# A change to a kernel

A Trainium2 kernel in Tile. Each change is traced through the code before it is run; then its result is given, and at the end why.

## The inputs

From the reference program:

~~~python
kernel_name = 'mk_decoder_preln_d2_seqx_r4_004f61'
~~~

The reference program's inputs, by name, type and shape:

~~~text
x: float32 [32, 100, 256]
ctx_768: float32 [32, 361, 192]
mask_BxS2_bk0: bool [32, 361]
mask_1x1xSxS2_bk0: bool [1, 1, 100, 361]
L0_attn_w_qkv: float32 [256, 768]
L0_attn_w_proj: float32 [256, 256]
L0_xattn_ln_x_g: float32 [192]
L0_xattn_ln_x_b: float32 [192]
L0_xattn_ln_l_g: float32 [256]
L0_xattn_ln_l_b: float32 [256]
L0_xattn_qn_g: float32 [64]
L0_xattn_kn_g: float32 [64]
L0_xattn_Wq: float32 [256, 256]
L0_xattn_Wkv: float32 [512, 192]
L0_xattn_Wlkv: float32 [512, 256]
L0_xattn_Wo: float32 [256, 256]
L0_xattn_bo: float32 [256]
L0_ffn_in_proj_w: float32 [768, 256]
L0_ffn_in_proj_b: float32 [768]
L0_ffn_out_proj_w: float32 [256, 256]
L0_ffn_out_proj_b: float32 [256]
L0_ffn_gate_w: float32 [8, 256]
L0_ffn_gate_b: float32 [8]
L0_ffn_expert_w: float32 [8, 256, 256]
L0_ffn_expert_b: float32 [8, 256]
L0_ffn_ln1_w: float32 [256]
L0_ffn_ln1_b: float32 [256]
L0_ffn_ln2_w: float32 [256]
L0_ffn_ln2_b: float32 [256]
L1_attn_wq: float32 [256, 256]
L1_attn_bq: float32 [256]
L1_attn_wk: float32 [256, 256]
L1_attn_bk: float32 [256]
L1_attn_wv: float32 [256, 256]
L1_attn_bv: float32 [256]
L1_attn_wo: float32 [256, 256]
L1_attn_bo: float32 [256]
L1_attn_w1: float32 [16, 256]
L1_attn_b1: float32 [256]
L1_attn_w2: float32 [256, 16]
L1_attn_b2: float32 [16]
L1_attn_hadamard: float32 [8, 8]
L1_attn_rot: float32 [16, 8, 3]
L1_xattn_ln_gamma: float32 [256]
L1_xattn_ln_beta: float32 [256]
L1_xattn_Wq: float32 [256, 1024]
L1_xattn_Wkv: float32 [192, 2048]
L1_xattn_Wo: float32 [1024, 256]
L1_xattn_bo: float32 [256]
L1_ffn_shared_w1: float32 [1024, 256]
L1_ffn_shared_w2: float32 [256, 1024]
L1_ffn_experts_w1: float32 [8, 1024, 256]
L1_ffn_experts_w2: float32 [8, 256, 1024]
L1_ffn_gate_w: float32 [8, 256]
~~~

## The kernel

This version passes the check below. Parts that the changes do not touch are left out, as marked.

~~~python
from contextlib import ExitStack
import numpy as np
import concourse.bass as bass
import concourse.tile as tile
from concourse import mybir
from concourse.masks import make_identity
from concourse._compat import with_exitstack
F32 = mybir.dt.float32
U8 = mybir.dt.uint8
U32 = mybir.dt.uint32
I32 = mybir.dt.int32
AF = mybir.ActivationFunctionType
ALU = mybir.AluOpType
AX = mybir.AxisListType
P = 128
B, T, D = 32, 100, 256
S2, DC = 361, 192
G = 4
NG = B // G
GT = G * T
H = 16
XH = 4
E = 8
HID = 1024
NTOK = B * T
# ... lines 26 to 31 stand in the diff
ROWS = [
    ("x0_bo", 256), ("f0_bv", 256), ("f0_bo", 256), ("f0_ln1w", 256), ("f0_ln1b", 256),
    ("f0_ln2w", 256), ("f0_ln2b", 256), ("f0_gb", 8), ("a1_bo", 256),
    ("x1_bo", 256), ("iota", 8),
]
COLS = [
    ("x0_xg", 2), ("x0_xb", 2), ("x0_lg", 2), ("x0_lb", 2), ("x0_qg", 1), ("x0_kg", 1),
    ("f0_bq", 2), ("f0_bk", 2), ("a1_bq", 2), ("a1_bk", 2), ("a1_bv", 2), ("a1_b1", 2), ("x1_g", 2),
    ("x1_b", 2), ("even", 1), ("odd", 1),
]
def places(names):
    at, out = 0, {}
    for name, n in names:
        out[name] = (at, at + n)
        at += n
    return out, at
ROW_AT, N_ROWS = places(ROWS)
COL_AT, N_COLS = places(COLS)
@with_exitstack
def kernel_body(ctx: ExitStack, tc: tile.TileContext, io: dict, out: bass.AP):
    nc = tc.nc
    const = ctx.enter_context(tc.tile_pool(name="const", bufs=1))
    small = ctx.enter_context(tc.tile_pool(name="small", bufs=3))
    dram = ctx.enter_context(tc.tile_pool(name="dram", bufs=1, space=bass.MemoryType.DRAM))
    psum = {}
    def share_psum(**bufs):
        for name in list(psum)[::-1]:
            psum.pop(name)[0].__exit__(None, None, None)
        for name, n in bufs.items():
            cm = tc.tile_pool(name=name, bufs=n, space=bass.MemoryType.PSUM)
            psum[name] = cm, cm.__enter__()
# ... lines 63 to 65 left out
    def mm_tile():
        return psum["mm"][1].tile([P, 512], F32, tag="mm", name="mm")
# ... lines 68 to 75 left out
    early_cm = tc.tile_pool(name="early", bufs=1)
    early = early_cm.__enter__()
    norms_cm = tc.tile_pool(name="norms", bufs=3)
    norms = norms_cm.__enter__()
    rows = early.tile([P, N_ROWS], F32, name="rows")
    cols = early.tile([P, N_COLS], F32, name="cols")
    causal = early.tile([T, T], F32, name="causal")
    def row(name, n=T):
        a, b = ROW_AT[name]
        return rows[:n, a:b]
# ... lines 86 to 88 left out
    def bc(ap, axis, n):
        ap = ap.unsqueeze(axis)
        shape = list(ap.shape)
        shape[axis] = n
        return ap.to_broadcast(shape)
# ... lines 94 to 100 left out
    def evac_affine(dst, src, scale=None, bias=None):
# ... lines 102 to 107 left out
        elif scale is None:
            nc.vector.tensor_scalar(dst, src, bias, None, ALU.add)
        elif bias is None:
# ... lines 111 to 113 left out
    def stats(src, n, np_=T, twice=False, tag=""):
        st = small.tile([P, G, 6], F32, tag="st", name="st")
        mv = norms.tile([P, G, 2], F32, tag="mv" + tag, name="mv")
        va = small.tile([P, G], F32, tag="va", name="va")
# ... lines 118 to 129 left out
    def centered(dst, src, n, mv_rs, np_=T):
        mv, rs = mv_rs
        for i in range(n):
            nc.vector.tensor_scalar(
                dst[:, i, :], src[:, i, :], mv[:np_, i, 0:1], rs[:np_, i : i + 1],
                ALU.subtract, ALU.mult,
# ... lines 136 to 158 left out
    def in_order(more=mybir.EngineType.Pool):
        e = mybir.EngineType
        return tc.manual_schedule(engines={e.PE, e.DVE, e.Activation, more})
    xpool_cm = tc.tile_pool(name="xp", bufs=1)
    xpool = xpool_cm.__enter__()
    xrows = [xpool.tile([T, G, ROW], F32, tag=f"x{g}", name=f"x{g}") for g in range(NG)]
    xs = [x[:, :, :D] for x in xrows]
# ... lines 166 to 168 left out
    def open_weights(n, bufs=1):
        side = ("left", "right")[n % 2]
        cm = tc.tile_pool(name=f"w{n}", bufs=bufs, side=side)
        wt_open[n] = cm
        return cm.__enter__()
    def close_weights(n):
        wt_open.pop(n).__exit__(None, None, None)
# ... lines 176 to 188 left out
    nc.scalar.dma_start(rows, io["rows"].to_broadcast([P, N_ROWS]))
    a0_wo = weight(w0, "a0_wo", D, D)
    for g in range(1, NG):
        load_x(g)
    def heads_attention(pool, w, wo, bias, norm, turn, res, fill):
        qTs, kTs, vas, sms, exs, eTs, backs, oTs, turned_ = {}, {}, {}, {}, {}, {}, {}, {}, {}
        def queries_or_keys(g, m):
# ... lines 196 to 204 left out
            if m < 2:
                for e, keep in enumerate((col("even"), col("odd"))):
# ... lines 207 to 212 left out
                    elif bias is None:
# ... lines 214 to 218 left out
            elif bias is None:
# ... lines 220 to 230 left out
        def values(s):
# ... lines 232 to 244 left out
            else:
                nc.vector.tensor_tensor(
                    v3[:, :, 0:16], p3, row(bias[2]).rearrange("p (h d) -> p h d", d=16), ALU.add
# ... lines 248 to 262 left out
        def masked(s, hf, ps):
            sm = pool.tile([T, 8, T], F32, tag="s", name="s", bufs=3)
            nc.vector.tensor_tensor(
                sm.rearrange("p (r j) k -> p r j k", r=2),
                ps[:T, :, :GT].rearrange("p r (j k) -> p r j k", k=T),
                bc(bc(causal, 1, 4), 1, 2), ALU.add,
            )
            sms[s, hf] = sm
        def lowered(s, hf):
            sm = sms[s, hf]
            nmx = small.tile([T, 8], F32, tag="nmx", name="nmx")
            nc.vector.tensor_reduce(nmx, sm, AX.X, ALU.max, negate=True)
            nc.gpsimd.tensor_tensor(sm, sm, bc(nmx, 2, T), ALU.add)
# ... lines 276 to 308 left out
        def divided(s):
# ... lines 310 to 315 left out
            rc = small.tile([T, H], F32, tag="rc", name="rc")
            nc.vector.reciprocal(rc, p3[:, :, 16])
            o = pool.tile([T, H, 16], F32, tag="o", name="o")
            nc.vector.tensor_tensor(o, p3[:, :, 0:16], bc(rc, 2, 16), ALU.mult)
# ... lines 320 to 337 left out
        with in_order():
# ... lines 339 to 351 left out
            for s in range(B + 1 + fill.steps):
                g, i = s // G + 1, s % G
                more = s + 1 < B
# ... lines 355 to 357 left out
                if g < NG:
# ... lines 359 to 362 left out
                if i >= 2 and g + 1 < NG:
                    norm(g + 1, i - 2)
                fill(s, 0)
                if more:
                    lowered(s + 1, 0)
                if 1 <= s <= B:
# ... lines 369 to 371 left out
                if s < B:
                    turn_weights(s)
                fill(s, 1)
# ... lines 375 to 377 left out
                if 1 <= s <= B:
# ... lines 379 to 381 left out
                if s < B:
                    sums(s)
                fill(s, 2)
                if 1 <= s <= B:
# ... lines 386 to 388 left out
                if i == 3 and g + 1 < NG:
                    norm(g + 1, 2)
                fill(s, 3)
# ... lines 392 to 399 left out
    with tc.tile_pool(name="a0", bufs=2) as pool:
        xns = {}
        def norm(g, part):
            if part == 0:
                xns[g] = stats(xs[g], G, tag="n")
            elif part == 1:
# ... lines 406 to 415 left out
        def fill(s, part):
            pass
        fill.steps = 0
        heads_attention(pool, a0_w, a0_wo, None, norm, turn_group, res, fill)
# ... lines 420 to 429 left out
    with tc.tile_pool(name="x0", bufs=2) as pool, tc.tile_pool(name="x0p", bufs=1) as fixed:
        cbuf, kbuf, mbuf = [], [], []
        for n in range(2):
            cb = fixed.tile([P, 3, DC], F32, tag=f"cb{n}", name=f"cb{n}")
            nc.gpsimd.memset(cb[96:128, 2, :], 0.0)
            cbuf.append(cb)
            mb = fixed.tile([T, NK], F32, tag=f"mb{n}", name=f"mb{n}")
            nc.gpsimd.memset(mb[:, S2:], 0.0)
            mbuf.append(mb)
        for n in range(3):
            kb = fixed.tile([P, 5, D], F32, tag=f"kb{n}", name=f"kb{n}")
            nc.gpsimd.memset(kb[96:128, 2:5, :], 0.0)
            kbuf.append(kb)
        gains = fixed.tile([P, 1], F32, name="gains")
# ... lines 444 to 547 left out
        def roots(b):
            ss = small.tile([P, 5 * XH], F32, tag="ss", name="ss")
            nc.vector.tensor_reduce(
                ss, kns[b].rearrange("p k (h d) -> p (k h) d", d=64), AX.X, ALU.add
            )
            rt = small.tile([P, 5 * XH], F32, tag="rt", name="rt")
# ... lines 554 to 557 left out
        def keys_normed(b):
            rn = small.tile([P, 5 * XH], F32, tag="rn", name="rn")
# ... lines 560 to 562 left out
            nc.gpsimd.tensor_tensor(
                kn_.rearrange("p k (h d) -> p (k h) d", d=64),
                kbs.pop(b).rearrange("p k (h d) -> p (k h) d", d=64), bc(rn, 2, 64), ALU.mult,
# ... lines 566 to 597 left out
        def scores(b, c):
            if c == 0:
                exs[b] = (
                    pool.tile([T, XH, NK], F32, tag="ex", name="ex"),
                    small.tile([T, XH], F32, tag="sm4", name="sm4"),
# ... lines 603 to 613 left out
            nmx = small.tile([T, 2], F32, tag="nmx", name="nmx")
# ... lines 615 to 625 left out
        def divided(b):
            ex, sm = exs[b]
            rc = small.tile([T, XH], F32, tag="rc4", name="rc4")
            nc.vector.reciprocal(rc, sm)
            nc.gpsimd.tensor_tensor(ex, ex, bc(rc, 2, NK), ALU.mult)
# ... lines 631 to 661 left out
        def output(b):
# ... lines 663 to 670 left out
            nc.gpsimd.tensor_tensor(xi, xi, row("x0_bo"), ALU.add)
        lns, lnTs = {}, {}
        def at(b, f, *args):
            if 0 <= b < B:
                f(b, *args)
        with in_order():
# ... lines 677 to 684 left out
            for n in range(-4, B + 1):
# ... lines 686 to 704 left out
                if (n + 5) % G >= 2 and g + 1 < NG:
# ... lines 706 to 709 left out
                if (n + 4) % G == 3 and g < NG:
                    lnTs[g] = latents_turned(lns.pop(g))
                at(n, sums)
    def top2(pool, val, n, iota8, np_=T):
        top = small.tile([P, G, 8], F32, tag="top", name="top")
        idx = small.tile([P, G, 8], U32, tag="idx", name="idx")
        idf = small.tile([P, G, 2], F32, tag="idf", name="idf")
        hot = small.tile([P, 2, G, 8], F32, tag="hot", name="hot")
# ... lines 718 to 721 left out
        for k in range(2):
            nc.vector.tensor_tensor(
                hot[:np_, k, :n, :], bc(iota8[:np_], 1, n),
                idf[:np_, :n, k : k + 1].to_broadcast([np_, n, 8]), ALU.is_equal,
            )
        return top, hot
# ... lines 728 to 745 left out
    with tc.tile_pool(name="f0", bufs=2) as pool:
        xls = {}
        xrs = {}
        def norm(g, part):
# ... lines 750 to 752 left out
            if part == 1:
# ... lines 754 to 758 left out
                nc.gpsimd.tensor_tensor(xr, xl, bc(rope[:, 0, :], 1, G), ALU.mult)
# ... lines 760 to 764 left out
            nc.gpsimd.tensor_tensor(
                xw2[:, :, :, e], xl2[:, :, :, 1 - e], bc(sn2[:, :, e], 1, G), ALU.mult
# ... lines 767 to 780 left out
        def rows_of(g, part):
            xl = xls[g]
            if part == 0:
                nc.gpsimd.tensor_tensor(xl, xl, bc(row("f0_bo"), 1, G), ALU.add)
            elif part == 1:
                parts[g] = stats(xl, G, tag="r")
            else:
                x1 = pool.tile([T, G, D], F32, tag="x1", name="x1")
                centered(x1, xl, G, parts[g])
                nc.gpsimd.tensor_tensor(x1, x1, bc(row("f0_ln1w"), 1, G), ALU.mult)
                nc.gpsimd.tensor_tensor(x1, x1, bc(row("f0_ln1b"), 1, G), ALU.add)
                x1s[g] = x1
                xls.pop(g)
        def gating(g, part):
            if part == 0:
                x1T = pool.tile([P, 2, GT], F32, tag="x1T", name="x1T")
                transposed(x1T, x1s[g], tiles=mm_tile)
                pg = mm_tile()
                for i in range(G):
                    project(
                        pg[:T, i * E : (i + 1) * E],
                        [x1T[:, c, i * T : (i + 1) * T] for c in range(2)],
                        [f0_wg[:, c, :] for c in range(2)],
                    )
                lg = small.tile([T, G, E], F32, tag="lg", name="lg")
                nc.vector.tensor_tensor(
                    lg, pg[:T, : G * E].rearrange("p (g e) -> p g e", e=E),
                    bc(row("f0_gb"), 1, G), ALU.add,
                )
                nmx = small.tile([T, G], F32, tag="nmg", name="nmg")
                nc.vector.tensor_reduce(nmx, lg, AX.X, ALU.max, negate=True)
                nc.vector.tensor_tensor(lg, lg, bc(nmx, 2, E), ALU.add)
                nc.scalar.activation(lg, lg, AF.Exp)
                x1Ts[g], parts[g] = x1T, lg
                return
            lg = parts.pop(g)
            sm = small.tile([T, G], F32, tag="smg", name="smg")
            nc.vector.tensor_reduce(sm, lg, AX.X, ALU.add)
            nc.vector.reciprocal(sm, sm)
            gt = small.tile([T, G, E], F32, tag="gt", name="gt")
            nc.vector.tensor_tensor(gt, lg, bc(sm, 2, E), ALU.mult)
            _, hot = top2(pool, gt, G, row("iota", P))
            wt = small.tile([T, G, E], F32, tag="wt", name="wt")
            nc.vector.tensor_tensor(wt, hot[:T, 0], hot[:T, 1], ALU.add)
            nc.vector.tensor_tensor(wt, wt, gt, ALU.mult)
            wts[g] = [wt]
        def gates_turned(g):
# ... lines 828 to 834 left out
            wtT = small.tile([E, GT], F32, tag="wtT", name="wtT", bufs=2)
            evac(wtT, pw[:E, :GT])
            wts[g].append(wtT)
# ... lines 838 to 859 left out
        def end(g, part):
            if part == 0:
                parts[g, "end"] = stats(x1s[g], G, tag="e")
                return
            yo = pool.tile([T, G, D], F32, tag="yo", name="yo", bufs=1)
            centered(yo, x1s.pop(g), G, parts.pop((g, "end")))
            nc.gpsimd.tensor_tensor(yo, yo, bc(row("f0_ln2w"), 1, G), ALU.mult)
            nc.gpsimd.tensor_tensor(yo, yo, bc(row("f0_ln2b"), 1, G), ALU.add)
            nc.gpsimd.tensor_tensor(xs[g], xs[g], yo, ALU.add)
        def fill(s, part):
            g, i = s // G, s % G
            if 1 <= g <= NG:
                for at, f, *args in (
                    (3, rows_of, 0), (4, rows_of, 1), (6, rows_of, 2), (9, gating, 0),
                    (11, gating, 1), (13, gates_turned),
# ... lines 875 to 877 left out
            if 3 <= g and i == 0 and part % 2 == 1:
                end(g - 3, part // 2)
            if 2 <= g <= NG + 1:
# ... lines 881 to 884 left out
        fill.steps = 2 * G
        heads_attention(
            pool, f0_w, f0_wo, ("f0_bq", "f0_bk", "f0_bv"), norm, turn_group, res, fill
# ... lines 888 to 904 left out
    with tc.tile_pool(name="a1", bufs=2) as pool, tc.tile_pool(name="a1p", bufs=1) as fixed:
        cs = fixed.tile([P, 2, 16], F32, name="cs")
        for k, shift in enumerate((np.pi / 2, 0.0)):
            a = fixed.tile([P, 16], F32, tag=f"ang{k}", name=f"ang{k}")
            t = fixed.tile([P, 16], F32, tag=f"turns{k}", name=f"turns{k}")
            nc.vector.tensor_scalar(a, a1_rot, 0.5, float(shift), ALU.mult, ALU.add)
            nc.vector.tensor_scalar(
                t, a, float(1 / (2 * np.pi)), 12582912.0, ALU.mult, ALU.add
            )
            nc.vector.tensor_scalar(
                t, t, 12582912.0, float(-2 * np.pi), ALU.subtract, ALU.mult
# ... lines 916 to 919 left out
        w2h = fixed.tile([P, 2, 32], F32, name="w2h")
# ... lines 921 to 929 left out
        b2h = fixed.tile([P, 1], F32, name="b2h")
        nc.vector.tensor_copy(b2h, ps[:, :1])
        xns, xTs, qks, vms, mos = {}, {}, {}, {}, {}
        def project_group(g, part):
            if part == 0:
                xns[g] = stats(xs[g], G, tag="n")
            elif part == 1:
# ... lines 937 to 939 left out
            elif part < 4:
# ... lines 941 to 950 left out
            elif part < 8:
# ... lines 952 to 963 left out
            elif part == 8:
                xm = pool.tile([P, 2, G], F32, tag="xm", name="xm")
                nc.vector.tensor_reduce(
                    xm, xTs[g].rearrange("p c (i t) -> p c i t", t=T), AX.X, ALU.add
                )
                vms[g] = xm
            elif part == 9:
# ... lines 971 to 984 left out
                own = pool.tile([P, 2, G, 32], F32, tag="own", name="own")
                nc.gpsimd.tensor_tensor(own, bc(vm, 3, 32), bc(a1_sel, 2, G), ALU.mult)
                vms[g] = own
            else:
                own = vms.pop(g)
                ps = mm_tile()
                project(
                    ps[:, :D], [own[:, c].rearrange("p i h -> p (i h)") for c in range(2)],
# ... lines 993 to 997 left out
        def first(g, m, i):
# ... lines 999 to 1065 left out
        def attend(g, part):
            if part == 0:
                qq, pk = sums_.pop((g, 0)), sums_.pop((g, 1))
                ext = pool.tile([P, 3], F32, tag="ext", name="ext")
                nc.vector.tensor_reduce(ext[:, 0:1], pk, AX.X, ALU.min)
                nc.vector.tensor_reduce(ext[:, 1:2], pk, AX.X, ALU.max)
                zero = pool.tile([P, T], F32, tag="zero", name="zero")
                nc.vector.tensor_scalar(zero, pk, 0.0, None, ALU.mult)
                nc.vector.tensor_reduce(ext[:, 2:3], zero, AX.X, ALU.add)
# ... lines 1075 to 1097 left out
            if part == 2:
                nc.gpsimd.tensor_tensor(xs[g], xs[g], bc(row("a1_bo"), 1, G), ALU.add)
# ... lines 1100 to 1111 left out
        }
        with in_order():
            for part in range(11):
                project_group(0, part)
            for n in range(16 * NG + 12):
                g, at = n // 16, n % 16
                if n >= 4 and n - 4 < 16 * NG:
                    second((n - 4) // 16, (n - 4) % 16 // 4, n % 4)
                if g < NG:
                    first(g, at // 4, n % 4)
                for back, f, *args in around[at]:
                    if 0 <= g + back < NG and not (f is rotated and (g + back, *args) not in ys):
                        f(g + back, *args)
    share_psum(sc=2, mm=3, po=1)
    close_weights(3)
    w5 = open_weights(5)
    def load_expert(e):
        w1 = w5.tile([P, 2, HID], F32, tag="w1", name="w1")
        nc.scalar.dma_start(w1, io["f1_w1"][e].rearrange("(c p) n -> p c n", p=P))
        w2 = w5.tile([P, 8, D], F32, tag="w2", name="w2")
        nc.scalar.dma_start(w2, io["f1_w2"][e].rearrange("(c p) n -> p c n", p=P))
        return w1, w2
    loaded = load_expert(0)
# ... lines 1135 to 1144 stand in the diff
        if part == 0:
            gated[g] = stats(xs[g], G, tag="n")
        elif part == 1:
            centered(xs[g], xs[g], G, gated[g])
            nc.sync.dma_start(
                xn_dram[g * GT : (g + 1) * GT, :].rearrange("(i t) d -> t i d", t=T), xs[g]
            )
        elif part == 2:
            gT = pool.tile([P, 2, GT], F32, tag="lnT", name="gT", bufs=1)
            transposed(gT, xs[g], tiles=mm_tile)
            gated[g] = gT
        elif part == 3:
            pg = mm_tile()
            for i in range(G):
                project(
                    pg[:T, i * E : (i + 1) * E],
                    [gated[g][:, c, i * T : (i + 1) * T] for c in range(2)],
                    [wg[:, c, :] for c in range(2)],
                )
            lg = small.tile([T, G, E], F32, tag="lg", name="lg")
            nc.vector.tensor_copy(lg, pg[:T, : G * E].rearrange("p (g e) -> p g e", e=E))
            top, hots = top2(pool, lg, G, row("iota", P))
# ... lines 1167 to 1181 stand in the diff
            g1 = small.tile([T, G], F32, tag="g1", name="g1")
            nc.vector.tensor_tensor(g1, df, g0, ALU.mult)
            gates = xrows[g][:, :, D : D + E]
# ... lines 1185 to 1190 stand in the diff
        def context(b):
            cT = pool.tile([P, 2, S2], F32, tag="cT", name="cT", bufs=3)
            nc.sync.dma_start(cT[:, 0, :], io["ctxT"][b, 0:P])
            for e in range(2):
# ... lines 1195 to 1208 stand in the diff
        nc.gpsimd.tensor_copy(m32, m8)
        some = fixed.tile([T, 2], F32, name="some")
        nc.vector.tensor_reduce(some[:, 0:1], m32, AX.X, ALU.max)
        nc.vector.reciprocal(some[:, 1:2], some[:, 0:1])
        valid = fixed.tile([T, 1], F32, name="valid")
        nc.vector.tensor_tensor(valid, some[:, 0:1], some[:, 1:2], ALU.mult)
        def normed(g):
            xn = pool.tile([T, G, D], F32, tag="xn", name="xn", bufs=1)
            layernorm(xn, xs[g], G, twice=True)
            return xn
        def turned(ln):
            lnT = pool.tile([P, 2, GT], F32, tag="lnT", name="lnT", bufs=1)
            transposed(lnT, ln, "x1_g", "x1_b")
            return lnT
        def queries(qT, lnT, m):
            ps = mm_tile()
            project(
                ps[:, :GT], [x1_wq[:, k, m * P : (m + 1) * P] for k in range(2)],
                [lnT[:, k, :] for k in range(2)],
            )
            nc.scalar.mul(qT[:, m, :], ps[:, :GT], -0.125)
        def query_tile():
            return pool.tile([P, 8, GT], F32, tag="qT", name="qT")
# ... lines 1232 to 1277 left out
        def scores(u, c, ex, sm):
# ... lines 1279 to 1289 left out
            nmx = small.tile([T, 2], F32, tag="nmx", name="nmx")
# ... lines 1291 to 1299 left out
        def divided(ex, sm):
            rc = small.tile([T, 4], F32, tag="rc4", name="rc4")
            nc.vector.reciprocal(rc, sm)
            nc.gpsimd.tensor_tensor(ex, ex, bc(rc, 2, S2), ALU.mult)
# ... lines 1304 to 1332 left out
        def finish(b, oT):
# ... lines 1334 to 1339 left out
            nc.gpsimd.tensor_tensor(xi, xi, row("x1_bo"), ALU.add)
            nc.sync.dma_start(x_dram[b * T : (b + 1) * T, :], xi)
        def weight_tiles():
            return (
                pool.tile([T, 4, S2], F32, tag="ex", name="ex", bufs=3),
                small.tile([T, 4], F32, tag="sm4", name="sm4"),
# ... lines 1346 to 1348 left out
        NU = 4 * B
        qTs, kTs, vbs, exs, eTs, oTs = {}, {}, {}, {}, {}, {}
        with tc.manual_schedule(engines={mybir.EngineType.PE}):
# ... lines 1352 to 1364 left out
            for n in range(NU + 1):
                g, at = n // 16, n % 16
                if g + 1 < NG:
# ... lines 1368 to 1373 left out
                        queries(qTs[g + 1], lnT, at - 8)
                if n % 4 == 0 and n // 4 + 2 < B:
                    cTs[n // 4 + 2] = context(n // 4 + 2)
                if n + 2 < NU:
                    kTs[n + 2] = keys(n + 2)
                if n + 1 < NU:
                    exs[n + 1] = weight_tiles()
                    scores(n + 1, 0, *exs[n + 1])
                v = n + 2 - n % 2
                if v < NU:
                    if n % 2 == 0:
                        vbs[v // 2] = value_tile()
                    values(vbs[v // 2], v, n % 2 == 1)
                if n + 1 < NU:
                    scores(n + 1, 1, *exs[n + 1])
                if n < NU:
                    eTs[n] = turn_weights(exs.pop(n)[0])
                if n + 1 < NU:
                    divided(*exs[n + 1])
                if n % 4 == 1 and n > 4:
                    finish(n // 4 - 1, oTs.pop(n // 4 - 1))
                if n >= 1:
                    u = n - 1
# ... lines 1397 to 1404 stand in the diff
    wx1_pool = wx1_cm.__enter__()
    wx1 = wx1_pool.tile([P, E, 2, HID], F32, name="wx1")
    fixed_cm = tc.tile_pool(name="f1r", bufs=1, side="right")
    fixed = fixed_cm.__enter__()
    w1s, w2s = loaded
    ti = fixed.tile([P, TILES], I32, name="ti")
    nc.gpsimd.iota(ti, pattern=[[1, TILES]], base=0, channel_multiplier=0)
    iota_f = fixed.tile([P, TILES], F32, name="iota_f")
    nc.gpsimd.tensor_copy(iota_f, ti)
# ... lines 1414 to 1430 stand in the diff
        NB = -(-NCH // 4)
        NHB = -(-NCH // 2)
        def rows_of(n):
            cn = min(4, NCH - 4 * n)
            xn = pool.tile([P, 4, D], F32, tag="xn", name="xn")
            nc.sync.dma_start(
                xn[:, :cn, :],
                xn_dram[512 * n : 512 * n + cn * P, :].rearrange("(c p) d -> p c d", p=P),
            )
            xns_[n] = xn
        def rows_turned(n):
            cn = min(4, NCH - 4 * n)
            xn = xns_.pop(n)
            xT = pool.tile([P, 2, 512], F32, tag="xT", name="xT")
            for c in range(2):
                pt = mm_tile()
                for i in range(cn):
                    nc.tensor.transpose(
                        pt[:, i * P : (i + 1) * P], xn[:, i, c * P : (c + 1) * P], ident
                    )
                evac(xT[:, c, : cn * P], pt[:, : cn * P])
            xTs_[n] = xT
        def chunks(h):
# ... lines 1454 to 1465 left out
            project(
                ps[:, :nt], [w1s[:, c, m * P : (m + 1) * P] for c in range(2)],
                [xTs_[h // 2][:, c, h % 2 * 256 : h % 2 * 256 + nt] for c in range(2)],
            )
            hT = pool.tile([P, 256], F32, tag="hT", name="hT", bufs=4)
            nc.scalar.activation(hT[:, :nt], ps[:, :nt], AF.Silu)
            hTs[h, m] = hT
        def added(h, m):
            if m == 0:
                held[h] = sc_tile()
            hT = hTs.pop((h, m))
            for i in range(len(chunks(h))):
                nc.tensor.matmul(
                    held[h][:, i, :D], hT[:, i * P : (i + 1) * P], w2s[:, m, :],
                    start=(m == 0), stop=(m == 7),
                )
            if m == 7:
                n = len(chunks(h))
                ps, acc = held.pop(h), accs[h]
                nc.vector.tensor_tensor(acc[:, :n, :], acc[:, :n, :], ps[:, :n, :D], ALU.add)
        def store(h):
            n = len(chunks(h))
            nc.sync.dma_start(
# ... lines 1489 to 1556 stand in the diff
            sum_rows(h)
        gating(pool, NG - 1, 1)
        rows_of(1)
        rows_turned(0)
        units = [(h, m) for h in range(NHB) for m in range(8)]
        for n in range(len(units) + 2):
            if n < len(units):
                h, m = units[n]
                if m == 2 and 0 < h < E + 1:
                    nc.sync.dma_start(
                        wx1[:, h - 1], io["f1_w1"][h].rearrange("(c p) n -> p c n", p=P)
                    )
                if m == 4 and h % 2 == 1 and h // 2 + 1 < NB:
                    rows_turned(h // 2 + 1)
                    if h // 2 + 2 < NB:
                        rows_of(h // 2 + 2)
                hidden(h, m)
            if n >= 2:
                added(*units[n - 2])
            if n >= 8 and n % 8 == 4:
# ... lines 1577 to 1590 stand in the diff
    early_cm.__exit__(None, None, None)
# ... lines 1592 to 1613 stand in the diff
                nc.tensor.transpose(
                    pt[:, c * P : (c + 1) * P], xgs[t][:, c * P : (c + 1) * P], ident
                )
            xT = pool.tile([P, 2, P], F32, tag="xgT", name="xgT")
            nc.vector.tensor_copy(xT.rearrange("p c t -> p (c t)"), pt[:, : 2 * P])
            xgTs[t] = xT
            experts_[t] = nc.tensor.value_load(number[0:1, t : t + 1], min_val=0, max_val=E - 1)
        def first(t):
            e, xT = experts_[t], xgTs.pop(t)
            ps = sc_tile()
            for n in range(2):
                project(
                    ps[:, n, :], [xT[:, c, :] for c in range(2)],
                    [wx1[:, bass.ds(e, 1), c, n * 512 : (n + 1) * 512] for c in range(2)],
                )
            h = pool.tile([P, HID], F32, tag="h", name="h")
            nc.scalar.activation(h, ps.rearrange("p a b -> p (a b)"), AF.Silu)
            hgTs[t] = h
        def hidden_turned(t):
            h = hgTs[t]
            hT = pool.tile([P, 8, P], F32, tag="hgT", name="hgT")
            for n in range(2):
                pt = mm_tile()
# ... lines 1637 to 1641 left out
                dst = hT[:, 4 * n : 4 * n + 4, :].rearrange("p m t -> p (m t)")
                if n == 0:
                    nc.scalar.copy(dst, pt)
                else:
                    nc.vector.tensor_copy(dst, pt)
            hgTs[t] = hT
        def second(t):
            e, hT, xg = experts_.pop(t), hgTs.pop(t), xgs.pop(t)
            po = po_tile()
            project(
                po[:, :D], [hT[:, m, :] for m in range(8)],
                [wx2[:, bass.ds(e, 1), m, :] for m in range(8)],
            )
            g = pool.tile([P, 1], F32, tag="gx", name="gx")
            ge = pool.tile([P, E], F32, tag="ge", name="ge")
            nc.vector.tensor_tensor(ge, xg[:, D : D + E], onehot[:, t, :], ALU.mult)
            nc.vector.tensor_reduce(g, ge, AX.X, ALU.add)
            y = pool.tile([P, D], F32, tag="y", name="y", bufs=3)
            nc.vector.tensor_scalar(y, po[:, :D], g, None, ALU.mult)
            nc.gpsimd.indirect_dma_start(
                acc_dram[:, :],
                bass.IndirectOffsetOnAxis(
                    ap=xg[:, D + E : ROW].bitcast(U32), axis=0
# ... lines 1665 to 1672 stand in the diff
            if t + 2 < TILES:
                turned(t + 2)
            if t >= 0:
                hidden_turned(t)
            if 0 <= t + 1 < TILES:
                first(t + 1)
            if t >= 0:
                second(t)
# ... lines 1681 to 1686 stand in the diff
    share_psum()
def _columns(v, p=P):
    c = np.zeros((P, v.size // p), v.dtype)
    c[:p] = v.reshape(-1, p).T
    return c
def _split(v):
    return np.stack([v[:P], np.tile(v[P:], 2)], axis=1)
def _by_rows(w):
    return w.reshape(2, 4, 32, -1).transpose(1, 0, 2, 3).reshape(w.shape)
def _layout(a):
    f = np.float32
    pos = np.arange(T, dtype=f)[:, None]
    inv = (f(1.0) / f(10000.0) ** (np.arange(0, 16, 2, dtype=f) / f(16))).astype(f)
    ang = pos * inv[None, :]
    cos = np.tile(np.repeat(np.cos(ang), 2, axis=1), (1, H))
    sin = np.tile(np.repeat(np.sin(ang), 2, axis=1) * np.tile([-1.0, 1.0], 8), (1, H))
    rope = np.stack([cos, sin], axis=1).astype(f)
    causal = np.where(np.tril(np.ones((T, T), bool)), 0.0, -1e30).astype(f)
    even = ((np.arange(P) // 16) % 2 == 0).astype(f)
    row = {
        "x0_bo": a["L0_xattn_bo"], "f0_bv": a["L0_ffn_in_proj_b"][512:],
        "f0_bo": a["L0_ffn_out_proj_b"], "f0_ln1w": a["L0_ffn_ln1_w"],
        "f0_ln1b": a["L0_ffn_ln1_b"], "f0_ln2w": a["L0_ffn_ln2_w"], "f0_ln2b": a["L0_ffn_ln2_b"],
        "f0_gb": a["L0_ffn_gate_b"], "a1_bo": a["L1_attn_bo"],
        "x1_bo": a["L1_xattn_bo"], "iota": np.arange(8, dtype=f),
# ... lines 1712 to 1729 left out
    rot = np.repeat(rot.transpose(1, 0, 2).reshape(4, 16), 32, axis=0)
# ... lines 1731 to 1741 left out
    return {
# ... lines 1743 to 1745 left out
        "rows": np.concatenate([row[n] for n, _ in ROWS])[None, :],
        "cols": np.concatenate([col[n] for n, _ in COLS], axis=1),
# ... lines 1748 to 1757 left out
        "a1_w": np.concatenate([a["L1_attn_wq"], a["L1_attn_wk"], a["L1_attn_wv"]], axis=1),
# ... lines 1759 to 1770 left out
def kernel(**inputs):
# ... lines 1772 to 1781 left out
    out = nc.dram_tensor("out_x", (NTOK, D), F32, kind="ExternalOutput").ap()
# ... lines 1783 to 1785 left out
    return r.results[0]["out_x"].reshape(B, T, D)
~~~

## The check

Each version is built for the chip and then run in the instruction-level simulator with its race detector on. The run must end, and the outputs must be finite and agree with the reference within bounds. A version can fail by a data race, a semaphore race, a deadlock, NaN or inf, wrong values, a read of memory that it has not written, or a refusal by the build. The simulator fills memory that was never written with NaN and refuses most reads of bytes that still belong to an earlier tile. Tile gives a tile its slot at its first write; tiles of one tag take their slots in the order in which the code first writes them, while other ready work may be reordered; a deadlock over slots is found when the kernel is built.

## Change 1, to the kernel above

~~~diff
--- before.py
+++ after.py
@@ -26,6 +26,7 @@
 NCH = NTOK // 128
 TILES = (2 * NTOK + E * 127) // 128
 ROW = D + E + 1
+RG = NTOK + P
 BIG = 3.0e38
 EPS = 1e-5
 CCH = [(0, 128), (128, 128), (256, 105)]
@@ -1135,10 +1136,18 @@
     x_dram = dram.tile([NTOK, D], F32, name="x_dram")
     xn_dram = dram.tile([NTOK, D], F32, name="xn_dram")
     acc_dram = dram.tile([NTOK + P, D], F32, name="acc_dram")
-    sorted_dram = dram.tile([TILES * P, ROW], F32, name="sorted_dram")
+    sorted_dram = dram.tile([E * RG + P, ROW], F32, name="sorted_dram")
     wg = early.tile([P, 2, E], F32, name="f1_wg")
     nc.scalar.dma_start(wg, io["f1_wg"].rearrange("(c p) n -> p c n", p=P))
-    hot = early.tile([T, 2, B, E], F32, name="hot1")
+    pos = w5.tile([T, 2, B], U32, name="pos1")
+    base = w5.tile([P, E], F32, name="base1")
+    nc.vector.tensor_scalar(base, row("iota", P), float(RG), None, ALU.mult)
+    before = w5.tile([T, 2, P], F32, name="before")
+    nc.gpsimd.memset(before, 1.0)
+    nc.gpsimd.affine_select(
+        before[:, 0, :], before[:, 0, :], pattern=[[1, P]], compare_op=ALU.is_gt,
+        fill=0.0, base=0, channel_multiplier=-1,
+    )
     gated = {}
     def gating(pool, g, part):
         own = slice(g * G, (g + 1) * G)
@@ -1167,15 +1176,21 @@
             df = small.tile([T, G], F32, tag="df", name="df")
             nc.vector.tensor_tensor(df, top[:T, :, 1], top[:T, :, 0], ALU.subtract)
             nc.scalar.activation(df, df, AF.Exp)
-            for k in range(2):
-                nc.gpsimd.tensor_copy(hot[:, k, own, :], hots[:T, k])
+            hs = w5.tile([T, G, E], F32, tag="hs", name="hs", bufs=2)
+            hc = w5.tile([T, G + 1, E], F32, tag="hc", name="hc", bufs=2)
+            nc.vector.tensor_tensor(hs, hots[:T, 0], hots[:T, 1], ALU.add)
+            nc.gpsimd.memset(hc[:, 0], 0.0)
+            for i in range(G):
+                nc.gpsimd.tensor_tensor(hc[:, i + 1], hc[:, i], hs[:, i], ALU.add)
+            hh = w5.tile([T, 2, G, E], F32, tag="hh", name="hh", bufs=2)
+            nc.gpsimd.tensor_copy(hh, hots[:T])
             nc.gpsimd.iota(
                 xrows[g][:, :, D + E : ROW].bitcast(I32), pattern=[[T, G], [0, 1]],
                 base=g * GT, channel_multiplier=1,
             )
-            gated[g] = df, hots
-        else:
-            df, hots = gated.pop(g)
+            gated[g] = df, hots, hs, hc, hh
+        elif part == 4:
+            df, hots, hs, hc, hh = gated[g]
             g0 = small.tile([T, G], F32, tag="g0", name="g0")
             nc.vector.tensor_scalar_add(g0, df, 1.0)
             nc.vector.reciprocal(g0, g0)
@@ -1185,6 +1200,38 @@
             nc.vector.tensor_tensor(gates, hots[:T, 0], bc(g0, 2, E), ALU.mult)
             nc.vector.tensor_tensor(hots[:T, 1], hots[:T, 1], bc(g1, 2, E), ALU.mult)
             nc.vector.tensor_tensor(gates, gates, hots[:T, 1], ALU.add)
+            pl = mm_tile()
+            n = G * E
+            nc.tensor.matmul(
+                pl[:, :n], before[:, 0, :], hs.rearrange("p i e -> p (i e)"),
+                start=True, stop=False,
+            )
+            nc.tensor.matmul(
+                pl[:, :n], before[:, 1, :], hc[:, :G].rearrange("p i e -> p (i e)"),
+                start=False, stop=True,
+            )
+            nc.tensor.matmul(
+                pl[:, n : n + E], before[:, 1, :], hc[:, G], start=True, stop=True
+            )
+            at = w5.tile([T, G, E], F32, tag="at", name="at", bufs=2)
+            nc.vector.tensor_tensor(
+                at, pl[:T, :n].rearrange("p (i e) -> p i e", e=E), bc(base[:T], 1, G), ALU.add
+            )
+            nc.vector.tensor_tensor(base, base, pl[:, n : n + E], ALU.add)
+            gated[g] = at, hh
+        else:
+            at, hh = gated.pop(g)
+            pf = w5.tile([T, 2, G], F32, tag="pf", name="pf", bufs=2)
+            for k in range(2):
+                nc.vector.tensor_tensor(hh[:, k], hh[:, k], at, ALU.mult)
+                nc.vector.tensor_reduce(pf[:, k, :], hh[:, k], AX.X, ALU.add)
+            nc.vector.tensor_copy(pos[:, :, own], pf)
+    def send(b, k):
+        return nc.gpsimd.indirect_dma_start(
+            sorted_dram[:, :],
+            bass.IndirectOffsetOnAxis(ap=pos[:, k, b : b + 1], axis=0),
+            xrows[b // G][:, b % G, :], None,
+        )
     with tc.tile_pool(name="x1", bufs=2) as pool, tc.tile_pool(name="x1p", bufs=1) as fixed:
         m8 = fixed.tile([T, S2], U8, name="m8")
         nc.sync.dma_start(m8, io["m1"])
@@ -1195,14 +1242,6 @@
                 nc.sync.dma_start(cT[64 * e : 64 * e + 64, 1, :], io["ctxT"][b, P:DC])
             return cT
         cTs = {b: context(b) for b in range(2)}
-        empty = fixed.tile([P, ROW], F32, name="empty")
-        nc.gpsimd.memset(empty, 0.0)
-        nc.sync.dma_start(acc_dram[NTOK:, :], empty[:, :D])
-        nc.gpsimd.iota(
-            empty[:, D + E : ROW].bitcast(I32), pattern=[[0, 1]], base=NTOK, channel_multiplier=1
-        )
-        for t in range(TILES):
-            nc.sync.dma_start(sorted_dram[t * P : (t + 1) * P, :], empty)
         mb = fixed.tile([T, S2], F32, name="mb1")
         nc.gpsimd.tensor_scalar(mb, m8, -BIG, BIG, ALU.mult, ALU.add)
         m32 = fixed.tile([T, S2], F32, name="m32")
@@ -1397,8 +1436,12 @@
                     if u % 4 == 0:
                         oTs[u // 4] = pool.tile([P, 8, T], F32, tag="oT", name="oT", bufs=1)
                     sums(u, eTs.pop(u), vbs[u // 2], oTs[u // 4])
-                if n >= 18 and (n - 18) % 16 < 5:
-                    gating(pool, (n - 18) // 16, (n - 18) % 16)
+                if n >= 18 and (n - 18) % 16 < 14:
+                    q, part = (n - 18) // 16, (n - 18) % 16
+                    if part < 6:
+                        gating(pool, q, part)
+                    else:
+                        send(q * G + (part - 6) // 2, part % 2)
             finish(B - 1, oTs.pop(B - 1))
     close_weights(4)
     wx1_cm = tc.tile_pool(name="wx1", bufs=1, side="right")
@@ -1414,17 +1457,37 @@
     iota8 = iota_f[:, :E]
     ones8 = fixed.tile([P, E], F32, name="ones8")
     nc.gpsimd.memset(ones8, 1.0)
-    before = fixed.tile([T, 2, P], F32, name="before")
-    nc.gpsimd.memset(before, 1.0)
-    nc.gpsimd.affine_select(
-        before[:, 0, :], before[:, 0, :], pattern=[[1, P]], compare_op=ALU.is_gt,
-        fill=0.0, base=0, channel_multiplier=-1,
+    pi = fixed.tile([P, 1], I32, name="pi")
+    nc.gpsimd.iota(pi, pattern=[[0, 1]], base=0, channel_multiplier=1)
+    part_f = fixed.tile([P, 1], F32, name="part_f")
+    nc.gpsimd.tensor_copy(part_f, pi)
+    empty = fixed.tile([P, ROW], F32, name="empty")
+    nc.gpsimd.memset(empty, 0.0)
+    nc.gpsimd.iota(
+        empty[:, D + E : ROW].bitcast(I32), pattern=[[0, 1]], base=NTOK, channel_multiplier=1
     )
-    pos = fixed.tile([T, 2, B], U32, name="pos1")
+    rest = fixed.tile([P, E], U32, name="rest1")
+    rows_at = fixed.tile([1, TILES], I32, name="rows_at1")
     onehot = fixed.tile([P, TILES, E], F32, name="onehot1")
     number = fixed.tile([1, TILES], I32, name="number1")
     sent = []
     SP = mybir.EngineType.SP
+    blocks_cm = tc.tile_pool(name="f1t", bufs=2, side="right")
+    blocks = blocks_cm.__enter__()
+    xgs = {}
+    def get(t):
+        xg = blocks.tile([P, ROW], F32, tag="xg", name="xg", bufs=6)
+        at = nc.sync.value_load(rows_at[0:1, t : t + 1], min_val=0, max_val=E * RG)
+        load = nc.sync.dma_start(xg, sorted_dram[bass.ds(at, P), :])
+        for put in sent:
+            tc.add_manual_dep(
+                load.ins, put.name,
+                mybir.DependencyInfo(
+                    mybir.DependencyClass.Sync, mybir.DependencyReason.DATA
+                ),
+                reason="all rows are there",
+            )
+        xgs[t] = xg
     with tc.tile_pool(name="f1s", bufs=2, side="right") as pool, in_order(SP):
         xns_, xTs_, hTs, accs, held = {}, {}, {}, {}, {}
         pace = pool.tile([1, 1], F32, name="pace", bufs=1)
@@ -1489,68 +1552,48 @@
                 acc_dram[256 * h : 256 * h + n * P, :].rearrange("(c p) d -> p c d", p=P),
                 accs.pop(h)[:, :n, :],
             )
-        def places_of():
-            hs = pool.tile([T, B, E], F32, name="hs", bufs=1)
-            nc.vector.tensor_tensor(hs, hot[:, 0], hot[:, 1], ALU.add)
-            flat = hs.rearrange("p c e -> p (c e)")
-            pr = mm_tile()
-            nc.tensor.matmul(pr[:, : B * E], before[:, 0, :], flat, start=True, stop=True)
-            pt = mm_tile()
-            nc.tensor.matmul(pt[:, : B * E], before[:, 1, :], flat, start=True, stop=True)
-            tot = pool.tile([P, E, B], F32, tag="tot", name="tot", bufs=1)
-            nc.vector.tensor_copy(tot, pt[:, : B * E].rearrange("p (c e) -> p e c", e=E))
-            go = pool.tile([P, E, B], F32, tag="go", name="go", bufs=1)
-            nc.gpsimd.memset(go, 1.0)
-            nc.gpsimd.memset(go[:, :, 0:1], 0.0)
-            cum = pool.tile([P, E, B], F32, tag="cum", name="cum", bufs=1)
-            nc.vector.tensor_tensor_scan(
-                cum.rearrange("p e c -> p (e c)"), go.rearrange("p e c -> p (e c)"),
-                tot.rearrange("p e c -> p (e c)"), 0.0, ALU.mult, ALU.add,
-            )
+        def blocks_of():
             nb = pool.tile([P, E], F32, tag="nb", name="nb", bufs=1)
-            nc.vector.tensor_scalar(
-                nb, cum[:, :, B - 1], 1.0 / 128, 0.49609375, ALU.mult, ALU.add
-            )
+            rest_f = pool.tile([P, E], F32, tag="restf", name="restf", bufs=1)
+            nc.vector.tensor_scalar(rest_f, base, part_f, None, ALU.add)
+            nc.vector.tensor_copy(rest, rest_f)
+            first = pool.tile([P, E], F32, tag="first", name="first", bufs=1)
+            nc.vector.tensor_scalar(first, iota8, float(RG), None, ALU.mult)
+            nc.vector.tensor_tensor(nb, base, first, ALU.subtract)
+            nc.vector.tensor_scalar(nb, nb, 1.0 / 128, 0.49609375, ALU.mult, ALU.add)
             nc.vector.tensor_scalar(nb, nb, 12582912.0, None, ALU.add)
             nc.vector.tensor_scalar(nb, nb, 12582912.0, None, ALU.subtract)
             end = pool.tile([P, E], F32, tag="end", name="end", bufs=1)
             nc.vector.tensor_tensor_scan(end, ones8, nb, 0.0, ALU.mult, ALU.add)
-            beg = pool.tile([P, E], F32, tag="beg", name="beg", bufs=1)
-            nc.vector.tensor_tensor(beg, end, nb, ALU.subtract)
-            nc.vector.tensor_scalar(beg, beg, 128.0, None, ALU.mult)
-            nc.vector.tensor_tensor(cum, cum, tot, ALU.subtract)
-            nc.vector.tensor_tensor(cum, cum, bc(beg, 2, B), ALU.add)
-            at = pool.tile([T, B, E], F32, tag="at", name="at", bufs=1)
-            nc.vector.tensor_tensor(
-                at, pr[:T, : B * E].rearrange("p (c e) -> p c e", e=E),
-                cum[:T].rearrange("p e c -> p c e"), ALU.add,
-            )
-            pf = pool.tile([T, 2, B], F32, tag="pf", name="pf", bufs=1)
-            for k in range(2):
-                nc.vector.tensor_tensor(hs, hot[:, k], at, ALU.mult)
-                nc.vector.tensor_reduce(pf[:, k, :], hs, AX.X, ALU.add)
-            nc.vector.tensor_copy(pos, pf)
+            nc.vector.tensor_tensor(nb, end, nb, ALU.subtract)
+            nc.vector.scalar_tensor_tensor(first, nb, -128.0, first, ALU.mult, ALU.add)
             le = pool.tile([P, TILES, E], F32, tag="le", name="le", bufs=1)
             nc.vector.tensor_tensor(le, bc(iota_f, 2, E), bc(end, 1, TILES), ALU.is_ge)
             ef = pool.tile([P, TILES], F32, tag="ef", name="ef", bufs=1)
             nc.vector.tensor_reduce(ef, le, AX.X, ALU.add)
+            none = pool.tile([P, TILES], F32, tag="none", name="none", bufs=1)
+            nc.vector.tensor_scalar(none, ef, float(E), None, ALU.is_ge)
             nc.vector.tensor_scalar(ef, ef, float(E - 1), None, ALU.min)
             nc.vector.tensor_copy(number, ef[0:1, :])
             nc.vector.tensor_tensor(
                 onehot, bc(iota8, 1, TILES), bc(ef, 2, E), ALU.is_equal
             )
-        def send(b):
-            for k in range(2):
-                put = nc.gpsimd.indirect_dma_start(
-                    sorted_dram[:, :],
-                    bass.IndirectOffsetOnAxis(ap=pos[:, k, b : b + 1], axis=0),
-                    xrows[b // G][:, b % G, :], None,
-                )
-                if sent:
-                    tc.keep_in_program_order(put)
-                    tc.declare_no_dep(put.ins, group="sends", reason="the places of tokens differ")
-                tc.add_to_no_dep_group("sends", put.ins)
-                sent.append(put.ins)
+            nc.vector.tensor_tensor(le, onehot, bc(first, 1, TILES), ALU.mult)
+            nc.vector.tensor_reduce(ef, le, AX.X, ALU.add)
+            nc.vector.scalar_tensor_tensor(ef, iota_f, 128.0, ef, ALU.mult, ALU.add)
+            off = pool.tile([P, TILES], F32, tag="off", name="off", bufs=1)
+            nc.vector.tensor_scalar(off, ef, -1.0, float(E * RG), ALU.mult, ALU.add)
+            nc.vector.tensor_tensor(off, off, none, ALU.mult)
+            nc.vector.tensor_tensor(ef, ef, off, ALU.add)
+            nc.vector.tensor_copy(rows_at, ef[0:1, :])
+        def put(at):
+            if sent:
+                tc.keep_in_program_order(at)
+                tc.declare_no_dep(at.ins, group="sends", reason="all places differ")
+            tc.add_to_no_dep_group("sends", at.ins)
+            sent.append(at.ins)
+        nc.sync.dma_start(acc_dram[NTOK:, :], empty[:, :D])
+        nc.sync.dma_start(sorted_dram[E * RG :, :], empty)
         gating(pool, NG - 1, 0)
         rows_of(0)
         for h in range(3):
@@ -1577,14 +1620,25 @@
                 store(n // 8 - 1)
                 if n // 8 + 2 < NHB:
                     sum_rows(n // 8 + 2)
-            if n in (4, 8, 12):
-                gating(pool, NG - 1, n // 4 + 1)
-            if n == 14:
-                places_of()
-            if n >= 27 and n % 7 == 6 and n // 7 < 3 + B // 4:
+            if n in (4, 8, 12, 14):
+                gating(pool, NG - 1, {4: 2, 8: 3, 12: 4, 14: 5}[n])
+            if n == 18:
+                blocks_of()
+            if n >= 16 and n % 2 == 0 and n < 32:
                 nc.gpsimd.tensor_copy(pace, hTs[units[n]][0:1, 0:1])
-                for b in range(4 * (n // 7) - 12, 4 * (n // 7) - 8):
-                    send(b)
+                for k in range(2):
+                    b = B - G + (n - 16) // 2
+                    if n < 24:
+                        put(send(b, k))
+                    else:
+                        e = n - 24 + k
+                        put(nc.gpsimd.indirect_dma_start(
+                            sorted_dram[:, :],
+                            bass.IndirectOffsetOnAxis(ap=rest[:, e : e + 1], axis=0), empty, None,
+                        ))
+            if n == 60:
+                for t in range(4):
+                    get(t)
         store(NHB - 1)
     xpool_cm.__exit__(None, None, None)
     norms_cm.__exit__(None, None, None)
@@ -1592,22 +1646,11 @@
     wx2_cm = tc.tile_pool(name="wx2", bufs=1)
     wx2_pool = wx2_cm.__enter__()
     wx2 = wx2_pool.tile([P, E, 8, D], F32, name="wx2")
-    with tc.tile_pool(name="f1t", bufs=2, side="right") as pool, in_order(SP):
+    pool = blocks
+    with in_order(SP):
         for e in range(E):
             nc.sync.dma_start(wx2[:, e], io["f1_w2"][e + 1].rearrange("(c p) n -> p c n", p=P))
-        xgs, xgTs, hgTs, experts_ = {}, {}, {}, {}
-        def get(t):
-            xg = pool.tile([P, ROW], F32, tag="xg", name="xg", bufs=6)
-            load = nc.sync.dma_start(xg, sorted_dram[t * P : (t + 1) * P, :])
-            for put in sent:
-                tc.add_manual_dep(
-                    load.ins, put.name,
-                    mybir.DependencyInfo(
-                        mybir.DependencyClass.Sync, mybir.DependencyReason.DATA
-                    ),
-                    reason="all rows are there",
-                )
-            xgs[t] = xg
+        xgTs, hgTs, experts_ = {}, {}, {}
         def turned(t):
             pt = mm_tile()
             for c in range(2):
@@ -1665,8 +1708,6 @@
                 ),
                 y, None, compute_op=ALU.add,
             )
-        for t in range(4):
-            get(t)
         for t in range(-2, TILES):
             if 0 <= t + 4 < TILES and t >= 0:
                 get(t + 4)
@@ -1681,6 +1722,7 @@
     for n in range(0, NTOK, 640):
         nc.sync.dma_start(out[n : n + 640, :], acc_dram[n : n + 640, :])
     wx2_cm.__exit__(None, None, None)
+    blocks_cm.__exit__(None, None, None)
     fixed_cm.__exit__(None, None, None)
     wx1_cm.__exit__(None, None, None)
     close_weights(5)
~~~

### Trace

1. Hunks in order.
 - `RG = NTOK + P` = 3328.
 - `sorted_dram` grows to `E * RG + P` = 26752 rows. `hot1` leaves `early`. `pos`, `base`, `before` move to or appear in `w5`.
 - `gating` part 3 adds tags `hs`, `hc`, `hh`. Part 4 adds three matmuls into one `mm` bank, `at`, and the update of `base`. Part 5 writes `pos[:, :, own]`. `send` is hoisted.
 - The `empty` block leaves `x1p`.
 - The x1 loop runs parts 0 to 5, then eight sends per group.
 - `f1r` gains `pi`, `part_f`, `empty`, `rest`, `rows_at`. `f1t` opens before `f1s`, and `get` reads a run-time row.
 - `places_of` becomes `blocks_of`. `put` collects 16 scatters. The loop gets new trigger numbers, and `get(0..3)` runs at n = 60.
 - The last phase uses `blocks`, closed at the end.

2. Ranks within a group. `before[:, 0, :]` keeps 1 where m − k > 0, so it sums earlier tokens of the item; `before[:, 1, :]` is all ones. `hc[:, 0]` is zeroed and `hc[:, i + 1] = hc[:, i] + hs[:, i]`. The first two matmuls (K = 100, M = 128, N = 32) give item i the ranks inside it plus the counts of items before it. The third puts the group totals in columns 32:40 on all 128 partitions. Adding `base` gives absolute rows.

3. Does the third matmul's `start=True` spoil the first group in that bank? It comes after the second, which ends that accumulation. The Trainium skill's PSUM page says such a matmul clears status bits over the bank, not data, and nothing accumulates into columns 0:32 afterwards. The output is 160 bytes per partition, inside one bank. Closed.

4. Is `base` read before its update, group by group? `at` reads `base[:T]`, then `base` is rewritten from `pl[:, n : n + E]`, both DVE accesses to a tracked tile. The initial value is `iota * 3328`, at most 23296, and sums stay below 26624, exact in fp32. Closed.

5. Is the one-hot copy clean? `hh` copies `hots[:T]` in part 3. Part 4 multiplies `hots[:T, 1]` by `g1` only afterwards, a tracked write after read. `hs` is also made in part 3. Part 5 reduces `hh * at` to one number per choice and copies it to U32. Shapes [T, G, E] and [T, 2, G] agree.

6. Loop counts in x1. q = 0: parts 0 to 5 at n = 18..23, sends at n = 24..31 with i = 0,0,1,1,2,2,3,3 and k = 0,1 in turn. A middle trip, q = 3: n = 66..79. The last, q = 6: n = 114..127; at n = 128 the part is 14 and is skipped. Group 7 is left for `f1s`. `finish(3)` is at n = 17, before group 0's part 0. `pos` is written in part 5 and the gates and index column in parts 3 and 4, all before the send reads them.

7. Slots: `hs`, `hc`, `hh`, `at` have two buffers each. Group g + 2 needs group g's release, whose last readers are parts 4 and 5 of g, some 30 trips earlier. `pl` takes one of three `mm` slots and is released by two DVE reads that need no later PE work. No cycle appears.

8. Are all 16 late scatters issued before use? n = 16,18,20,22 give b = 28..31 with k = 0,1; n = 24..30 give e = 0..7. Parts 4 and 5 of group 7 run at n = 12 and 14, before the first send. `blocks_of` at n = 18 writes `rest` before n = 24. `pace` reads `hTs[units[n]]`, made by `hidden` in the same trip and popped two trips later. With NHB = 13 there are 104 units, so n = 60 is reached.

9. Can a block hold an unwritten row? Expert e with count c has sends at rows 0..c−1 and empties at c..c+127 of its region. Blocks reach at most 128·ceil(c/128) ≤ c + 127. The largest c is 3200, and 3200 + 127 = 3327 is below 3328, so no region spills over. With c = 0 no block is assigned. Unused blocks get `none` = 1 and `ef` = 26624; rows 26624..26751 are written by `sorted_dram[E * RG :, :]`. The bound `max_val=E * RG` plus 128 ends exactly at the tensor's end.

10. Row arithmetic. `nb` rounds c/128 + 0.49609375: c = 128 gives 1, c = 129 gives 2. `end - nb` is the first block, and `first` = e·3328 − 128·beg. The `onehot` reduction picks it, and 128·t is added. `number` and `onehot` use `ef` before it is overwritten, and `none` is taken before the clamp to 7. Good.

11. Do the early sends, which are not in `sent`, race with the loads? They carry no no-dep declaration, so Tile tracks each as a write of `sorted_dram`. The store of the spare rows and the first `put` (made with `sent` empty) also carry their normal dependencies. Every load has explicit dependencies on all 16 entries of `sent`, and reads a tracked tensor. So the chain early sends, first put, load is ordered. The 16 puts are mutually undeclared, but their rows are all different by step 9.

12. Can SP's program order hang? At n = 60 SP waits for puts whose inputs come from n ≤ 30 work. The `xn_dram` store of group 7's part 1 was issued earlier on SP. The `store` and `rows_of` DMAs needed before n = 30 precede the loads. Nothing the puts need lies behind them.

13. Operands. `part_f` is a [P, 1] fp32 scalar. The GpSimd operands are all SBUF; the PSUM reads are DVE with one PSUM input each. `empty` gives index NTOK + p, inside `acc_dram`, unique within a scatter; its gates are zero. `before` is initialised in full. All indices are U32 or I32.

14. Space. x1: `w5` gains 256 + 32 + 1024 + 256 + 320 + 512 + 256 + 64 = 2720 bytes; `hot1` (2048) and the old `empty` (1060) go, so it does not grow. In `f1s`, `f1t` now coexists: `xg` 6360, `xgT` 2048, `h` 8192, `hgT` 8192, `y` 3072, small ones, near 28000 bytes; `f1s` itself loses about 5 KiB. Beside it stand `wx1` 65536, `xpool` 33920, `w5` about 19100, `f1r` about 4000, `early` about 9900 and `f1s` roughly 34000, plus `small` and others near 10000. The sum is near 205000 against about 212992. The `accs` tiles are left out, so the exact total cannot be formed. Pool nesting on the right side is last in, first out.

15. Weighing: arithmetic, coverage and order all close on printed lines. The riskiest new access is the load at a run-time row, closed by the `rest` scatters and the loop over `sent`. The leftover doubt is space in `f1s`, which would be a build refusal. The forecast is a pass.

Verdict before the run: it passes the check (chance of passing: 76 in 100).

### Result

The version passed the check. It also gave the right result on a Trainium2 chip.

## Why change 1 passed

A near version was refused by the build:

~~~text
ValueError: Not enough space for pool "f0" with 113.28125 kb per partition, max_allocated=0 in MemoryType.SB. There was 112.625 kb per partition left
  Pool allocated at kernel.py:747
  line 1829, in kernel: kernel_body(tc, io, out)
~~~

From that version to this one (the hunks that bear on the fault; 3 others are left out):

~~~diff
--- before.py
+++ after.py
@@ -1140,8 +1140,8 @@
     wg = early.tile([P, 2, E], F32, name="f1_wg")
     nc.scalar.dma_start(wg, io["f1_wg"].rearrange("(c p) n -> p c n", p=P))
-    pos = early.tile([T, 2, B], U32, name="pos1")
-    base = early.tile([P, E], F32, name="base1")
+    pos = w5.tile([T, 2, B], U32, name="pos1")
+    base = w5.tile([P, E], F32, name="base1")
     nc.vector.tensor_scalar(base, row("iota", P), float(RG), None, ALU.mult)
-    before = early.tile([T, 2, P], F32, name="before")
+    before = w5.tile([T, 2, P], F32, name="before")
     nc.gpsimd.memset(before, 1.0)
     nc.gpsimd.affine_select(
@@ -1177,11 +1177,11 @@
             nc.vector.tensor_tensor(df, top[:T, :, 1], top[:T, :, 0], ALU.subtract)
             nc.scalar.activation(df, df, AF.Exp)
-            hs = small.tile([T, G, E], F32, tag="hs", name="hs", bufs=2)
-            hc = small.tile([T, G + 1, E], F32, tag="hc", name="hc", bufs=2)
+            hs = w5.tile([T, G, E], F32, tag="hs", name="hs", bufs=2)
+            hc = w5.tile([T, G + 1, E], F32, tag="hc", name="hc", bufs=2)
             nc.vector.tensor_tensor(hs, hots[:T, 0], hots[:T, 1], ALU.add)
             nc.gpsimd.memset(hc[:, 0], 0.0)
             for i in range(G):
                 nc.gpsimd.tensor_tensor(hc[:, i + 1], hc[:, i], hs[:, i], ALU.add)
-            hh = small.tile([T, 2, G, E], F32, tag="hh", name="hh", bufs=2)
+            hh = w5.tile([T, 2, G, E], F32, tag="hh", name="hh", bufs=2)
             nc.gpsimd.tensor_copy(hh, hots[:T])
             nc.gpsimd.iota(
@@ -1214,5 +1214,5 @@
                 pl[:, n : n + E], before[:, 1, :], hc[:, G], start=True, stop=True
             )
-            at = small.tile([T, G, E], F32, tag="at", name="at", bufs=2)
+            at = w5.tile([T, G, E], F32, tag="at", name="at", bufs=2)
             nc.vector.tensor_tensor(
                 at, pl[:T, :n].rearrange("p (i e) -> p i e", e=E), bc(base[:T], 1, G), ALU.add
@@ -1222,5 +1222,5 @@
         else:
             at, hh = gated.pop(g)
-            pf = small.tile([T, 2, G], F32, tag="pf", name="pf", bufs=2)
+            pf = w5.tile([T, 2, G], F32, tag="pf", name="pf", bufs=2)
             for k in range(2):
                 nc.vector.tensor_tensor(hh[:, k], hh[:, k], at, ALU.mult)
~~~

The fragile place is the `f0` pool, which never sees the new tiles in use yet shares SBUF with every pool open around it. `small` and `early` open at the start and both stay open through `f0`. `w5` opens only at `w5 = open_weights(5)`, after the `a1` block and so after `f0` has closed.

The near version put the new tiles in `early` and `small`. In bytes per partition, `early` gained `pos1` 256, `base1` 32 and `before` 1024, which is 1312, and lost `hot1`, 2048. That is 736 less. `small` gained `hs` 256, `hc` 320, `hh` 512, `at` 256 and `pf` 64 with two buffers each, which is 1408. The net is +672.

The message asks for 113.28125 kb and finds 112.625 kb: 0.65625 kb short, exactly 672 bytes. The count therefore implies that `f0` had no spare bytes before the change.

Here the same tiles come from `w5.tile(...)`, so during `f0` only the loss of `hot1` is felt and 2048 bytes become free. The rule, that a pool must fit beside all pools open at that time, comes from the message. The near version was refused by the build and so was never simulated: the behaviour of its other lines was not tested.

The trace in hindsight. The forecast was right. Steps 2 to 12 settled values, coverage and order. Step 14 put the new tiles in `w5` and summed x1 and `f1s`, but never asked about `f0`, where the near version broke. Step 14 rested on a guess for `f1s`, "roughly 34000", with the `accs` tiles left out; step 11 on Tile tracking the undeclared sends. The pass settles both doubts for the simulator, and the separate chip run gave the right result.

To carry over. When a change adds tiles to a pool opened early, recount every later pool that is open beside it, including phases that never use the tiles; the tightest phase may be one the diff does not touch.
